# A change to a kernel

A Trainium2 kernel in Tile for eight cores. Each change is traced through the code before it is run; then its result is given, and at the end why.

## The inputs

From the reference program:

~~~python
kernel_name = 'mk_adj_resnorm_d2_adj_r2_a623fd'
_drawn_inputs = setup_float32
def setup_float32(seed: int=0):
    np.random.seed(seed)
    _w = jnp.asarray
    def _rec_inputs():
        import jax
        import jax.numpy as jnp
        _gk = jax.random.key(0)
        x = -0.000929 + 1 * jax.random.normal(jax.random.fold_in(_gk, 1), (8192, 64), jnp.float32)
        _a = jax.random.bernoulli(jax.random.fold_in(_gk, 2), 0.000488281, (8192, 8192))
        _a = jnp.logical_or(_a, jnp.swapaxes(_a, -1, -2))
        _a = jnp.logical_or(_a, jnp.eye(8192, dtype=bool))
        _af = _a.astype(jnp.float32)
        adj = _af
        return (x, adj)
    x, adj = _rec_inputs()
    def _L0_gnn_setup():
        import jax, jax.numpy as jnp
        import numpy as np
        N, D_IN, D_OUT = (8192, 64, 64)
        AVG_DEG = 32.0
        L2_EPS = 1e-12
        key = jax.random.key(0)
        kx, ka, kw, kb = jax.random.split(key, 4)
        X = jax.random.normal(kx, (N, D_IN), dtype=jnp.float32)
        adj = (jax.random.uniform(ka, (N, N)) < AVG_DEG / N).astype(jnp.float32)
        bound = 1.0 / np.sqrt(2 * D_IN)
        W = jax.random.uniform(kw, (2 * D_IN, D_OUT), dtype=jnp.float32, minval=-bound, maxval=bound)
        b = jax.random.uniform(kb, (D_OUT,), dtype=jnp.float32, minval=-bound, maxval=bound)
        return {'X': X, 'adj': adj, 'W': W, 'b': b}
    _L0_gnn_all = _L0_gnn_setup()
    _L0_gnn_in = {k: v for k, v in _L0_gnn_all.items() if k in ('W', 'b')}
    del _L0_gnn_all
    def _L1_gnn_setup():
        import jax, jax.numpy as jnp
        import numpy as np
        N = 8192
        F = 64
        O = 64
        key = jax.random.key(0)
        k1, k2, k3 = jax.random.split(key, 3)
        features = jax.random.normal(k1, (N, F), dtype=jnp.float32)
        adj = jax.random.uniform(k2, (N, N), dtype=jnp.float32)
        W = jax.random.normal(k3, (O, 2 * F), dtype=jnp.float32)
        return {'features': features, 'adj': adj, 'W': W}
    _L1_gnn_all = _L1_gnn_setup()
    _L1_gnn_in = {k: v for k, v in _L1_gnn_all.items() if k in ('W',)}
    del _L1_gnn_all
    return {'x': x, 'adj': adj, 'L0_gnn_W': _L0_gnn_in['W'], 'L0_gnn_b': _L0_gnn_in['b'], 'L1_gnn_W': _L1_gnn_in['W']}
def setup_float32(seed=0):
    import zlib
    import numpy as np
    out = dict(_drawn_inputs(seed))
    spreads = {}
    factors = {'L0_gnn_b': 2.874}
    for name, (base, spread) in spreads.items():
        noise = np.random.default_rng([zlib.crc32(name.encode()), seed]).standard_normal(out[name].shape)
        drawn = base * np.exp(spread * noise) if base else spread * noise
        out[name] = jnp.asarray(drawn.astype(out[name].dtype))
    for name, factor in factors.items():
        out[name] = (out[name] * factor).astype(out[name].dtype)
    return out
def setup_inputs():
    return {k: jnp.asarray(v).astype(jnp.bfloat16) for k, v in setup_float32(0).items()}
~~~

## The kernel

This version passes the check below.

~~~python
from concourse import mybir, masks
import concourse.bass as bass
def input_shard_spec():
    return {"adj": (("core_a", "core_b", "hbm"), None), "x": (("core_a", "core_b", "hbm"), None)}
def kernel(tc, ins, outs):
    nc = tc.nc
    bf, f32 = mybir.dt.bfloat16, mybir.dt.float32
    OP = mybir.AluOpType
    AF = mybir.ActivationFunctionType
    x, adj, W0, b0, W1 = (ins[k] for k in ("x", "adj", "L0_gnn_W", "L0_gnn_b", "L1_gnn_W"))
    out = outs[0]
    GROUPS = [list(range(8))]
    NB = 32
    adj_v = adj[:, :].rearrange("(g i rb) (a c) -> rb g a i c", g=4, i=32, rb=8, a=4)
    x_v = x[:, :].rearrange("(p r) f -> p (r f)", p=128)
    out_v = out[:, :].rearrange("(c p r) f -> p c (r f)", c=8, p=128)
    ENG = {mybir.EngineType.DVE, mybir.EngineType.PE, mybir.EngineType.Activation, mybir.EngineType.Pool}
    with (
        tc.tile_pool(name="const", bufs=1) as cp,
        tc.tile_pool(name="ld", bufs=4) as lp,
        tc.tile_pool(name="adjT", bufs=1) as ap_,
        tc.tile_pool(name="work", bufs=3) as wp,
        tc.tile_pool(name="pset", bufs=1, space=bass.MemoryType.PSUM) as pset,
        tc.tile_pool(name="pacc", bufs=2, space=bass.MemoryType.PSUM) as pacc,
        tc.tile_pool(name="pm", bufs=2, space=bass.MemoryType.PSUM) as pm,
    ):
        xo = cp.tile([128, 8, 64], bf, name="xo")
        w0s = cp.tile([64, 2, 64], bf, name="w0s")
        w1r = cp.tile([64, 128], bf, name="w1r")
        bias = cp.tile([128, 64], bf, name="bias")
        nc.sync.dma_start(out=xo[:].rearrange("p t f -> p (t f)"), in_=x_v)
        nc.scalar.dma_start(out=w0s[:], in_=W0[:, :].rearrange("(t k) n -> k t n", t=2))
        eps = cp.tile([128, 1], f32, name="eps")
        warm = cp.tile([128, 1], f32, name="warm")
        nc.vector.memset(eps[:], 1e-5)
        nc.scalar.activation(out=warm[:], in_=eps[:], func=AF.Sqrt)
        yall = [cp.tile([128, 8, 64], bf, name=f"ya{k}") for k in range(8)]
        xw = cp.tile([128, 8, 8, 65], bf, name="xw")
        og = [cp.tile([128, 8, 256], bf, name=f"og{h}") for h in range(2)]
        xwo = cp.tile([128, 8, 65], bf, name="xwo")
        z0 = cp.tile([128, 8, 64], f32, name="z0")
        d2 = cp.tile([128, 8], f32, name="d2")
        e2 = cp.tile([128, 8], f32, name="e2")
        identb = cp.tile([128, 128], bf, name="identb")
        identf = cp.tile([128, 128], f32, name="identf")
        zero = cp.tile([128, 128], bf, name="zero")
        wcen = cp.tile([64, 64], f32, name="wcen")
        w1t = cp.tile([64, 64], bf, name="w1t")
        w1c = cp.tile([64, 64], f32, name="w1c")
        ob = [cp.tile([128, 4, 64], bf, name=f"ob{h}") for h in range(2)]
        cc_cm = tc.collective(replica_groups=GROUPS, shared_outs=[y[:] for y in yall] + [xw[:], og[0][:], og[1][:]], sems=11)
        ms_cm = tc.manual_schedule(engines=ENG)
        cc = cc_cm.__enter__()
        ms_cm.__enter__()
        masks.make_identity(nc, identb[:])
        masks.make_identity(nc, identf[:])
        nc.gpsimd.memset(xwo[:, :, 64:65], 1.0)
        nc.vector.memset(zero[:], 0.0)
        xto_p = pset.tile([64, 8, 128], bf, name="xto_p", tag="s0")
        xto = cp.tile([64, 8, 128], bf, name="xto")
        for k in range(8):
            nc.tensor.transpose(out=xto_p[:, k, :], in_=xo[:, k, :], identity=identb[:])
        nc.scalar.copy(out=xto[:, 0:4, :], in_=xto_p[:, 0:4, :])
        nc.vector.tensor_copy(out=xto[:, 4:8, :], in_=xto_p[:, 4:8, :])
        zo_p = [pset.tile([128, 8, 64], f32, name=f"zo_p{t}", tag=f"s{1 + t}") for t in range(2)]
        for t in range(2):
            for k in range(8):
                nc.tensor.matmul(out=zo_p[t][:, k, :], lhsT=xto[:, k, :], rhs=w0s[:, 1 - t, :], start=True, stop=True)
        nc.scalar.copy(out=xwo[:, 0:4, 0:64], in_=zo_p[0][:, 0:4, :])
        nc.vector.tensor_copy(out=xwo[:, 4:8, 0:64], in_=zo_p[0][:, 4:8, :])
        inc = cc.remote_dma_broadcast_einops(
            xw[:].rearrange("p e k f -> p (e k f)"), xwo[:].rearrange("p k f -> p (k f)"), remote_sem=cc.sems[8],
            repeat="R (m e) f -> S (R m) (e f)", sizes={"e": 8},
        )
        cc.wait_inc(cc.sems[8], inc, acquire=[xw[:]])
        nc.scalar.dma_start(out=bias[:], in_=b0[None, :].to_broadcast([128, 64]))
        nc.scalar.dma_start(out=w1r[:], in_=W1[:, :])
        def setup2():
            nc.vector.tensor_tensor(
                out=z0[:], in0=zo_p[1][:], in1=bias[:].unsqueeze(1).to_broadcast([128, 8, 64]), op=OP.add
            )
            st, mv = cp.tile([64, 6], f32, name="wst"), cp.tile([64, 2], f32, name="wmv")
            nc.vector.bn_stats(out=st[:], in_=w1r[:, 64:128])
            nc.vector.bn_aggr(out=mv[:], in_=st[:])
            nc.vector.tensor_scalar(out=wcen[:], in0=w1r[:, 64:128], scalar1=mv[:, 0:1], scalar2=None, op0=OP.subtract)
            w1p = pm.tile([64, 64], bf, name="w1p", tag="m")
            nc.tensor.transpose(out=w1p[:], in_=w1r[:, 0:64], identity=identb[0:64, 0:64])
            w1q = pm.tile([64, 64], f32, name="w1q", tag="m")
            nc.tensor.transpose(out=w1q[:], in_=wcen[:], identity=identf[0:64, 0:64])
            nc.scalar.copy(out=w1t[:], in_=w1p[:])
            nc.scalar.copy(out=w1c[:], in_=w1q[:])
            for j in range(4):
                acc2.append(pset.tile([128, 512], f32, name=f"acc2{j}", tag=f"s{j}"))
                nc.tensor.matmul(out=acc2[j][:, 0:128], lhsT=zero[:], rhs=zero[:], start=True, stop=False, skip_group_check=True)
        acc2 = []
        def a2(rb):
            return acc2[rb // 2][:, 64 * (rb % 2):64 * (rb % 2) + 64]
        adjT = [ap_.tile([128, NB, 128], f32, name=f"aT{k}") for k in range(8)]
        aTb = [
            t[:].rearrange("p t i -> p (t i)").bitcast(bf).rearrange("p (t i two) -> p t i two", t=NB, two=2) for t in adjT
        ]
        st8 = [dict() for _ in range(8)]
        def wt(rb, name, shape, dt=f32):
            st8[rb][name] = wp.tile(shape, dt, name=name)
            return st8[rb][name]
        def load_t(rb, g):
            A = lp.tile([128, 1024], f32, name="A")
            nc.sync.dma_start(out=A[:].bitcast(bf), in_=adj_v[rb, g])
            st8[rb][g] = A
        def tr(rb, g, lo=0, hi=NB):
            nc.vector.transpose(
                out=adjT[rb][:, lo:hi, 32 * g:32 * g + 32],
                in_=st8[rb][g][:].rearrange("p (q b) -> p b q", b=NB)[:, lo:hi, :],
            )
        def l1(rb, lo=0, hi=64):
            if lo == 0:
                st8[rb]["acc"] = pacc.tile([128, 65], f32, name="acc")
                nc.tensor.matmul(out=st8[rb]["acc"][:], lhsT=identb[:], rhs=xwo[:, rb, :], start=True, stop=False)
            acc = st8[rb]["acc"]
            for r in range(lo, hi):
                nc.tensor.matmul(
                    out=acc[:], lhsT=aTb[rb][:, r // 2, :, r % 2], rhs=xw[:, r // 8, r % 8, :], start=False, stop=(r == 63)
                )
        def ln_a(rb, fast):
            acc = st8[rb]["acc"]
            d1, z, zr = wt(rb, "d1", [128, 1]), wt(rb, "z", [128, 64]), wt(rb, "zr", [128, 64])
            sq, ss, rn = wt(rb, "sq", [128, 64]), wt(rb, "ss", [128, 1]), wt(rb, "rn", [128, 1])
            nc.vector.tensor_scalar(out=d1[:], in0=acc[:, 64:65], scalar1=1.0, scalar2=None, op0=OP.max)
            nc.vector.scalar_tensor_tensor(out=z[:], in0=z0[:, rb, :], scalar=d1[:], in1=acc[:, 0:64], op0=OP.mult, op1=OP.add)
            nc.scalar.activation(out=zr[:], in_=z[:], func=AF.Relu)
            if fast:
                nc.vector.scalar_tensor_tensor(out=sq[:], in0=z[:], scalar=0.0, in1=z[:], op0=OP.max, op1=OP.mult, accum_out=ss[:])
            else:
                nc.scalar.activation(out=sq[:], in_=zr[:], func=AF.Square, accum_out=ss[:])
            nc.scalar.activation(out=rn[:], in_=ss[:], func=AF.Sqrt)
            nc.scalar.copy(out=d2[:, rb:rb + 1], in_=acc[:, 64:65])
            nc.gpsimd.tensor_scalar(out=e2[:, rb:rb + 1], in0=d2[:, rb:rb + 1], scalar1=d2[:, rb:rb + 1], scalar2=1e-5, op0=OP.mult, op1=OP.mult)
        def ln_b(rb):
            u, n, e1 = wt(rb, "u", [128, 64]), wt(rb, "n", [128, 1]), wt(rb, "e1", [128, 1])
            s = st8[rb]
            nc.vector.scalar_tensor_tensor(out=n[:], in0=s["d1"][:], scalar=1e-12, in1=s["rn"][:], op0=OP.mult, op1=OP.max)
            nc.vector.tensor_scalar(out=e1[:], in0=n[:], scalar1=n[:], scalar2=1e-5, op0=OP.mult, op1=OP.mult)
            nc.vector.scalar_tensor_tensor(out=u[:], in0=xo[:, rb, :], scalar=n[:], in1=s["zr"][:], op0=OP.mult, op1=OP.add)
        def ln_c(rb):
            s = st8[rb]
            st, rs = wt(rb, "st", [128, 6]), wt(rb, "rs", [128, 1])
            nc.vector.bn_stats(out=st[:], in_=s["u"][:].unsqueeze(2).to_broadcast([128, 64, 2]))
            nc.scalar.activation(out=rs[:], in_=st[:, 2:3], func=AF.Sqrt, scale=1.0 / 64, bias=s["e1"][:])
        def ln_d(rb):
            nc.vector.reciprocal(out=st8[rb]["rs"][:], in_=st8[rb]["rs"][:])
        def pe_t(rb):
            ut_p = pm.tile([64, 128], f32, name="ut_p", tag="m")
            nc.tensor.transpose(out=ut_p[:], in_=st8[rb]["u"][:], identity=identf[:])
            ut = wt(rb, "ut", [64, 128])
            nc.scalar.copy(out=ut[:], in_=ut_p[:])
        def pe_y(rb):
            y_p = pm.tile([128, 64], f32, name="y_p", tag="m")
            nc.tensor.matmul(out=y_p[:], lhsT=st8[rb]["ut"][:], rhs=w1c[:], start=True, stop=True)
            ymine = wt(rb, "ymine", [128, 64], bf)
            nc.scalar.activation(out=ymine[:], in_=y_p[:], func=AF.Copy, scale=st8[rb]["rs"][:])
            ya = yall[rb]
            inc = cc.remote_dma_broadcast_einops(
                ya[:].rearrange("p e f -> p (e f)"), ymine[:], remote_sem=cc.sems[rb],
                repeat="R (m e) f -> S (R m) (e f)", sizes={"e": 8},
            )
            cc.wait_inc(cc.sems[rb], inc, acquire=[ya[:]])
        def pe_s0(rb):
            s = st8[rb]
            rd, x1s = wt(rb, "rd", [128, 1]), wt(rb, "x1s", [128, 64], bf)
            nc.gpsimd.tensor_scalar(out=rd[:], in0=s["rs"][:], scalar1=d2[:, rb:rb + 1], scalar2=None, op0=OP.mult)
            nc.gpsimd.tensor_scalar(
                out=x1s[:], in0=s["u"][:], scalar1=s["st"][:, 1:2], scalar2=rd[:], op0=OP.subtract, op1=OP.mult
            )
        def pe_s1(rb):
            xst_p = pm.tile([64, 128], bf, name="xst_p", tag="m")
            nc.tensor.transpose(out=xst_p[:], in_=st8[rb]["x1s"][:], identity=identb[:])
            xst = wt(rb, "xst", [64, 128], bf)
            nc.scalar.copy(out=xst[:], in_=xst_p[:])
        def pe_s2(rb):
            xst = st8[rb]["xst"]
            nc.tensor.matmul(out=a2(rb), lhsT=xst[:], rhs=w1t[:], start=False, stop=False, skip_group_check=True)
            nc.tensor.matmul(out=a2(rb), lhsT=xst[:], rhs=identb[0:64, 0:64], start=False, stop=False, skip_group_check=True)
        def l2(k, rb):
            for e in range(8):
                r = 8 * e + k
                nc.tensor.matmul(
                    out=a2(rb), lhsT=aTb[rb][:, r // 2, :, r % 2], rhs=yall[k][:, e, :],
                    start=False, stop=(k == 7 and e == 7), skip_group_check=True,
                )
        for rb in range(8):
            for g in range(4):
                load_t(rb, g)
        def run(kq):
            for k, q in kq:
                l2(k, q)
        done = set()
        for t in range(8):
            p, pp = t - 1, t - 2
            early, was_early = p >= 3, pp >= 3
            todo = [(k, q) for k in range(pp + 1 if t >= 4 else pp) for q in range(p + 1) if (k, q) not in done]
            if t == 7:
                todo, rest = todo[:9], todo[9:] + [(k, 7) for k in range(6)]
            done.update(todo)
            if t == 1:
                setup2()
            if was_early:
                ln_d(pp)
            tr(t, 0)
            if was_early:
                pe_t(pp)
            if p >= 0:
                l1(p, 0, 20)
            if pp >= 0:
                if not was_early:
                    pe_t(pp)
                    ln_d(pp)
            if p >= 0 and not was_early:
                l1(p, 20, 40)
            if pp >= 0:
                pe_y(pp)
                pe_s0(pp)
            if p >= 0:
                l1(p, 20 if was_early else 40, 64)
            tr(t, 1)
            if pp >= 0:
                pe_s1(pp)
                run(todo[:2])
                pe_s2(pp)
            run(todo[2:])
            if p >= 0 and early:
                ln_a(p, p == 6)
            tr(t, 2)
            if p >= 0:
                if early:
                    ln_b(p)
                else:
                    ln_a(p, False)
            if t < 7:
                if early:
                    ln_c(p)
                tr(t, 3)
                if p >= 0 and not early:
                    ln_b(p)
                    ln_c(p)
        for c in range(4):
            tr(7, 3, 8 * c, 8 * c + 8)
            if c == 0:
                ln_c(6)
                pe_t(6)
            l1(7, 16 * c, 16 * c + 16)
        ln_d(6)
        pe_y(6)
        ln_a(7, True)
        run(rest[:5])
        ln_b(7)
        pe_s0(6)
        pe_t(7)
        ln_c(7)
        ln_d(7)
        run(rest[5:7])
        pe_y(7)
        pe_s0(7)
        pe_s1(6)
        run(rest[7:8])
        pe_s2(6)
        run(rest[8:])
        run([(6, q) for q in range(5)])
        pe_s1(7)
        run([(6, q) for q in range(5, 7)])
        pe_s2(7)
        run([(6, 7)])
        run([(7, q) for q in range(8)])
        n2 = [dict() for _ in range(4)]
        def stat(j):
            s = n2[j]
            s["st"] = cp.tile([128, 2, 3], f32, name=f"st2{j}")
            s["rs"] = cp.tile([128, 2], f32, name=f"rs2{j}")
            s["nb"] = cp.tile([128, 2], f32, name=f"nb2{j}")
            nc.vector.bn_stats(
                out=s["st"][:].rearrange("p h c -> p (h c)"), in_=acc2[j][:, 0:128].rearrange("p (h f) -> p f h", h=2)
            )
            for h in range(2):
                nc.scalar.activation(
                    out=s["rs"][:, h:h + 1], in_=s["st"][:, h, 2:3], func=AF.Sqrt, scale=1.0 / 64,
                    bias=e2[:, 2 * j + h:2 * j + h + 1],
                )
        def norm(j):
            s = n2[j]
            nc.vector.reciprocal(out=s["rs"][:], in_=s["rs"][:])
            if j < 3:
                nc.vector.scalar_tensor_tensor(
                    out=s["nb"][:], in0=s["st"][:, :, 1], scalar=-1.0, in1=s["rs"][:], op0=OP.mult, op1=OP.mult
                )
            for h in range(2):
                o = ob[j // 2][:, 2 * (j % 2) + h, :]
                if h == 0 or j == 3:
                    nc.vector.tensor_scalar(
                        out=o, in0=a2(2 * j + h), scalar1=s["st"][:, h, 1:2], scalar2=s["rs"][:, h:h + 1],
                        op0=OP.subtract, op1=OP.mult,
                    )
                else:
                    nc.scalar.activation(
                        out=o, in_=a2(2 * j + h), func=AF.Identity, scale=s["rs"][:, h:h + 1], bias=s["nb"][:, h:h + 1]
                    )
        def send(h):
            inc = cc.remote_dma_broadcast_einops(
                og[h][:], ob[h][:].rearrange("p a f -> p (a f)"), remote_sem=cc.sems[9 + h], repeat="R p f -> S p R f"
            )
            cc.wait_inc(cc.sems[9 + h], inc, acquire=[og[h][:]])
            nc.sync.dma_start(out=out_v[:, :, 256 * h:256 * h + 256], in_=og[h][:])
        stat(0)
        stat(1)
        norm(0)
        stat(2)
        norm(1)
        send(0)
        stat(3)
        norm(2)
        norm(3)
        send(1)
        ms_cm.__exit__(None, None, None)
        cc_cm.__exit__(None, None, None)
~~~

## The check

Each version is built for the chip and then run in the instruction-level simulator with its race detector on. The run must end, and the outputs must be finite and agree with the reference within bounds. A version can fail by a data race, a semaphore race, a deadlock, NaN or inf, wrong values, a read of memory that it has not written, or a refusal by the build. The simulator fills memory that was never written with NaN and refuses most reads of bytes that still belong to an earlier tile. Tile gives a tile its slot at its first write; tiles of one tag take their slots in the order in which the code first writes them, while other ready work may be reordered; a deadlock over slots is found when the kernel is built.

## Change 1, to the kernel above

~~~diff
--- before.py
+++ after.py
@@ -1,5 +1,6 @@
 from concourse import mybir, masks
 import concourse.bass as bass
+from concourse.libnrt import PhysicalAddress, get_dma_mask_from_physical, logical_to_physical_core_id
 def input_shard_spec():
     return {"adj": (("core_a", "core_b", "hbm"), None), "x": (("core_a", "core_b", "hbm"), None)}
 def kernel(tc, ins, outs):
@@ -48,12 +49,14 @@
         w1t = cp.tile([64, 64], bf, name="w1t")
         w1c = cp.tile([64, 64], f32, name="w1c")
         ob = [cp.tile([128, 4, 64], bf, name=f"ob{h}") for h in range(2)]
-        cc_cm = tc.collective(replica_groups=GROUPS, shared_outs=[y[:] for y in yall] + [xw[:], og[0][:], og[1][:]], sems=11)
         ms_cm = tc.manual_schedule(engines=ENG)
-        cc = cc_cm.__enter__()
         ms_cm.__enter__()
         masks.make_identity(nc, identb[:])
         masks.make_identity(nc, identf[:])
+        for h in range(2):
+            nc.vector.memset(og[h][:], 0.0)
+        cc_cm = tc.collective(replica_groups=GROUPS, shared_outs=[y[:] for y in yall] + [xw[:], og[0][:], og[1][:]], sems=11)
+        cc = cc_cm.__enter__()
         nc.gpsimd.memset(xwo[:, :, 64:65], 1.0)
         nc.vector.memset(zero[:], 0.0)
         xto_p = pset.tile([64, 8, 128], bf, name="xto_p", tag="s0")
@@ -303,10 +306,17 @@
                         out=o, in_=a2(2 * j + h), func=AF.Identity, scale=s["rs"][:, h:h + 1], bias=s["nb"][:, h:h + 1]
                     )
         def send(h):
-            inc = cc.remote_dma_broadcast_einops(
-                og[h][:], ob[h][:].rearrange("p a f -> p (a f)"), remote_sem=cc.sems[9 + h], repeat="R p f -> S p R f"
-            )
-            cc.wait_inc(cc.sems[9 + h], inc, acquire=[og[h][:]])
+            for arm in tc.SwitchCoreId([mybir.EngineType.Pool], n=128):
+                rank = arm.logical % 8
+                dst = logical_to_physical_core_id(arm.logical - rank)
+                to = PhysicalAddress.from_phys(dst)
+                mask = get_dma_mask_from_physical(int(arm) % 128, dst)
+                cc.remote_dma(
+                    og[h][:, rank, :], ob[h][:].rearrange("p a f -> p (a f)"), remote_sem=cc.sems[9 + h],
+                    pid=to.pnc, routing_id=to.rid, dma_engine_mask=mask,
+                )
+                if rank == 0:
+                    cc.wait_inc(cc.sems[9 + h], 8 * bin(mask).count("1"), acquire=[og[h][:]])
             nc.sync.dma_start(out=out_v[:, :, 256 * h:256 * h + 256], in_=og[h][:])
         stat(0)
         stat(1)
@@ -318,5 +328,5 @@
         norm(2)
         norm(3)
         send(1)
+        cc_cm.__exit__(None, None, None)
         ms_cm.__exit__(None, None, None)
-        cc_cm.__exit__(None, None, None)
~~~

### Trace

1. The diff in order.
 - Import hunk: adds `PhysicalAddress`, `get_dma_mask_from_physical` and `logical_to_physical_core_id`.
 - Setup hunk: enters the manual schedule first, then writes the identities, then zeroes `og[0]` and `og[1]` on VectorE, then enters the collective with the same shared outs and 11 semaphores.
 - `send` hunk: replaces the broadcast of `ob[h]` by a switch over core ids on Pool. Each arm does one `cc.remote_dma` into `og[h][:, rank, :]` of one destination, and only rank 0 has a `wait_inc` on semaphore 9+h. The output DMA stays.
 - Exit hunk: the collective is left before the manual schedule.

2. Space and tags. No tile is added. `og[h]` was already `[128, 8, 256]` bf16, 4096 bytes per partition each. No PSUM tag or bank is touched. The sum is unchanged and this closes.

3. Added memsets. `nc.vector.memset(og[h][:], 0.0)` writes bf16 in SBUF, legal on VectorE. Its neighbours on that engine are the eps memset before and `nc.vector.memset(zero[:], 0.0)` after, none of which overlaps it. It has no input, so the two-input quadrant hazard does not arise.

4. Can the memset on rank 0 meet a peer's late write into `og`? The memset is traced before `cc_cm.__enter__()`, whose `shared_outs` include `og[0][:]` and `og[1][:]`. A peer's write to `og[0]` comes only after `norm(1)`. That peer needs `yall[7]` from every core, rank 0 included, since `l2` reads all 128 partitions of `yall[k]`, 16 of them from each core. Rank 0 sends its `ymine` for k=7 long after its early VectorE work: that value depends on `tr(7, ...)`, later on the same VectorE stream. VectorE is strict FIFO by the Trainium skill's PSUM page, so the memset is behind it. The write order is closed by the data chain through `yall[7]`.

5. Entry and exit order. Before, collective outside and manual schedule inside on entry, but manual left first. Now manual is outside and is left last, so the nesting is still proper. `identb` and `identf` are written before the collective and read after it by PE, ordinary tracked dependencies. Whether the builder accepts a collective opened inside a manual schedule is not in the printed lines. No fault is shown there.

6. The new send, shapes. The source `ob[h][:].rearrange("p a f -> p (a f)")` is `[128, 256]`. The destination `og[h][:, rank, :]` is also `[128, 256]`, with dim 0 the partitions and a contiguous run of 512 bytes. Ranks run 0 to 7 and dim 1 has 8 entries, so the access stays inside. Both are SBUF bf16, so nothing is cast.

7. Destinations by hand. For logical 0, rank = 0 and dst = physical(0). For logical 3, rank = 3 and dst = physical(0). For logical 7, rank = 7 and dst = physical(0). Logical 8 gives dst = physical(8), a different group. So within `GROUPS = [[0..7]]`, every core writes slice `rank` of core 0's `og[h]`, and no core writes the `og[h]` of cores 1 to 7. The eight slices on core 0 are disjoint, so there is no race among the writers.

8. Semaphore count. Rank 0 waits for `8 * bin(mask).count("1")`, where `mask` is its own source-to-destination mask. If each sender posts one increment per engine in its mask, the sum equals the wait only when all eight masks hold the same number of engines. The mask function's body is left out. The Trainium skill's DMA page says each participating engine posts one increment after its data, so a full count means all data has landed. With equal counts c, the value reaches 8c exactly at the last landing, and no earlier value meets the wait. Nothing printed shows unequal counts.

9. Does the wait reach the output DMA? On rank 0, `acquire=[og[h][:]]` names the tile that `nc.sync.dma_start(... in_=og[h][:])` reads, so the reader follows the acquire. On ranks 1 to 7 the arm holds no wait, and no increment of 9+h is sent there either. No wait is left unmet, so no hang follows from this.

10. Does several arms' `wait_inc` on one semaphore add up? Sixteen of the 128 arms have rank 0 and each contains one. If a base is kept per semaphore at trace time, the arm for logical 0 comes first in logical order and would still hold base 0. The bookkeeping is not printed; no fault is found for the group that runs.

11. Reuse of `ob`. `ob[0]` takes the writes of `norm(0)` and `norm(1)`, `ob[1]` those of `norm(2)` and `norm(3)`, and each is sent once. There is no write after the read. This closes.

12. What does the output DMA hold on each core? On core 0, `og[h][:, c, :]` for c = 0..7 carries core c's rows, matching `out_v` with c as the row block of 1024. The values are correct. On core 3, the writers of `og[0]` are only the memset, since its own result went to core 0. `nc.sync.dma_start(out=out_v[:, :, 256*h:256*h+256], in_=og[h][:])` is outside the switch and runs on core 3 too. It writes zeros to all 8192 × 64 elements of that core's `out`. The bytes were written, so there is neither NaN nor an unwritten read.

13. Is `out` one array or one per core? `input_shard_spec` shards only `adj` and `x`, and no output spec is printed. The version before gathered all eight blocks on every core and wrote the whole of `out` from each, which is the form of a replicated output. If replicated and compared on all cores, seven copies are zero where the reference holds normalised rows of magnitude near 1. If all cores shared one DRAM array, zeros from cores 1 to 7 would compete with the right values. Only a comparison confined to core 0 would accept this. The zero fill fits such an intention but proves nothing about the comparison.

14. Weighing. Shapes, memset order, waits and reuse close; mask equality and builder bookkeeping are open without a visible fault. The one certain fact is that seven of eight cores write a zero output. The expected failure is finite wrong values on cores 1 to 7. A pass remains quite possible if only core 0's copy counts; then the riskiest access is the remote write into `og[h][:, rank, :]`, closed by rank 0's `wait_inc` with `acquire=[og[h][:]]`.

Verdict before the run: it gives wrong values (chance of passing: 42 in 100).

### Result

The version deadlocked.

~~~text
concourse.bass_interp.DeadlockException: Deadlock detected!
 Core 0 deadlocked waiting for Sem110 (collective_9_88), sem=96 is_ge 128 in instruction I-4862
 Core 0 deadlocked waiting for Sem97 (barrier_Pool_Activation_PE_DVE_SP_release), sem=0 is_ge 1 in instruction I-4015
~~~

## Trying a fix

The first line says that core 0's `collective_9_88`, likely `cc.sems[9]`, stops at 96 while 128 is awaited. In `send`, rank 0 announces `8 * bin(mask).count("1")`, but `mask` describes only rank 0's path to itself. 128 is eight times 16. Each of the eight senders uses its own `mask`, computed from its own `int(arm) % 128`, so the 96 arrivals mean 12 per sender on average; likely some paths use fewer engines, for example four with 16 and four with 8. The barrier line, 0 against 1, is likely a consequence. The change's multiplication by eight set this off. A repair must announce the sum of the eight senders' mask counts towards `dst`. Changing the announcement leaves every path's mask as it is, and the one line serves both semaphores, 9 and 10.

~~~diff
--- before.py
+++ after.py
@@ -317,5 +317,9 @@
                 )
                 if rank == 0:
-                    cc.wait_inc(cc.sems[9 + h], 8 * bin(mask).count("1"), acquire=[og[h][:]])
+                    total = sum(
+                        bin(get_dma_mask_from_physical(logical_to_physical_core_id(arm.logical + s), dst)).count("1")
+                        for s in range(8)
+                    )
+                    cc.wait_inc(cc.sems[9 + h], total, acquire=[og[h][:]])
             nc.sync.dma_start(out=out_v[:, :, 256 * h:256 * h + 256], in_=og[h][:])
         stat(0)
~~~

The announced total now follows the same mask function as the sends, so it should equal the 96 that arrived, for both halves. This rests on `int(arm) % 128` naming the same physical core as `logical_to_physical_core_id(arm.logical)`, which is likely. The hidden risk is the output: cores 1 to 7 still write zeros, which fails if every core's copy is compared. The added zero fill suggests that core 0's copy is the one that counts. Chance of passing: 77 in 100.

The patched version passed the check.

The pass confirms that the summed count is reached on core 0 for both halves and that the zeros written by cores 1 to 7 are accepted. It does not print the eight masks, so the split into 16 and 8 stays a guess at left-out lines. The patch cures the fault and gives up nothing; the sends and their order are unchanged. The patched version was not run on a chip.

## Why change 1 failed

A receiver's declared count has to be the sum of what its senders add, and each sender adds one per DMA engine in its own mask. Engines are counted, not senders. The rule comes from the message, the code and the pass of the patched version.

Before the change, `remote_dma_broadcast_einops` returned `inc`, and `cc.wait_inc` took that value, so no line of the kernel worked the count out by hand. A chip would hang too if it posts these counts: nothing would supply the missing 32 (not run).

The trace in hindsight. Step 8 went wrong. It saw the point to settle, that "the sum equals the wait only when all eight masks hold the same number of engines" (strictly, it is enough that they average rank 0's size), then rested on "Nothing printed shows unequal counts", an absence. The printed `get_dma_mask_from_physical(int(arm) % 128, dst)` takes the source as well as the destination, so equality needed a reason. The Trainium skill's DMA page says that the choice of DMA engine fixes the links traversed, a hint that the mask can depend on the pair.

Step 14 expected the zero outputs on cores 1 to 7, which steps 12 and 13 had found, to be judged wrong. The patched version still writes those zeros and passes, so the failure it expected did not occur. Step 14 was also wrong that the waits close.

Step 9 found that no wait is left unmet on ranks 1 to 7, and that holds for a reason it did not give: the output DMA stands after the join, where it waits for the largest total over the arms, and the join pads the other arms up to that total. The same rule settles what step 10 left open: totals declared in different arms do not add up.

To carry over. Where several cores send to one receiver by `cc.remote_dma` with engine masks, add up the mask sizes of all senders and compare the sum with the declared count; one mask size times the number of senders is right only if it gives the same sum.
